# A change to a kernel

A Trainium2 kernel in Tile. Each change is traced through the code before it is run; then its result is given, and at the end why.

## The inputs

From the reference program:

~~~python
kernel_name = 'mk_conv_seq_d2_conv_nchw64_00641c'
def setup_inputs(seed: int = 0):
    np.random.seed(seed)
    _w = jnp.asarray
    def _rec_inputs():
        import jax
        import jax.numpy as jnp
        _gk = jax.random.key(seed)
        x = -0.0005207 + 1.001 * jax.random.normal(jax.random.fold_in(_gk, 1), (8, 64, 64, 64), jnp.float32)
        return x
    x = _rec_inputs()
    def _L0_conv_setup():
        import jax, jax.numpy as jnp
        import numpy as np
        B, C, H, W = (8, 64, 64, 64)
        C8 = C // 8
        key = jax.random.key(seed)
        ks = jax.random.split(key, 4)
        x = jax.random.normal(ks[0], (B, C, H, W), dtype=jnp.float32)
        Wf = jax.random.normal(ks[1], (C8, C), dtype=jnp.float32) * (1.0 / np.sqrt(C))
        Wg = jax.random.normal(ks[2], (C8, C), dtype=jnp.float32) * (1.0 / np.sqrt(C))
        Wh = jax.random.normal(ks[3], (C, C), dtype=jnp.float32) * (1.0 / np.sqrt(C))
        bf = jnp.zeros((C8,), dtype=jnp.float32)
        bg = jnp.zeros((C8,), dtype=jnp.float32)
        bh = jnp.zeros((C,), dtype=jnp.float32)
        return {'x': x, 'Wf': Wf, 'bf': bf, 'Wg': Wg, 'bg': bg, 'Wh': Wh, 'bh': bh}
    _L0_conv_all = _L0_conv_setup()
    _L0_conv_in = {k: v for k, v in _L0_conv_all.items() if k in ('Wf', 'bf', 'Wg', 'bg', 'Wh', 'bh', )}
    del _L0_conv_all
    def _L1_conv_setup():
        import jax, jax.numpy as jnp
        import numpy as np
        GROUPS = 8
        EPS = 1e-05
        def group_norm(x, gamma, beta):
            b, c, h, w = x.shape
            xg = x.reshape(b, GROUPS, c // GROUPS, h, w)
            mu = jnp.mean(xg, axis=(2, 3, 4), keepdims=True)
            var = jnp.mean((xg - mu) ** 2, axis=(2, 3, 4), keepdims=True)
            xn = ((xg - mu) * jax.lax.rsqrt(var + EPS)).reshape(b, c, h, w)
            return xn * gamma[None, :, None, None] + beta[None, :, None, None]
        key = jax.random.key(seed)
        ks = jax.random.split(key, 4)
        b, c, h, w = (4, 64, 64, 64)
        x = jax.random.normal(ks[0], (b, c, h, w), dtype=jnp.float32)
        gamma = jnp.ones((c,), dtype=jnp.float32)
        beta = jnp.zeros((c,), dtype=jnp.float32)
        w_qkv = jax.random.normal(ks[1], (3 * c, c), dtype=jnp.float32) * (1.0 / np.sqrt(c))
        b_qkv = jnp.zeros((3 * c,), dtype=jnp.float32)
        w_proj = jax.random.normal(ks[2], (c, c), dtype=jnp.float32) * (1.0 / np.sqrt(c))
        b_proj = jnp.zeros((c,), dtype=jnp.float32)
        return {'x': x, 'gamma': gamma, 'beta': beta, 'w_qkv': w_qkv, 'b_qkv': b_qkv, 'w_proj': w_proj, 'b_proj': b_proj}
    _L1_conv_all = _L1_conv_setup()
    _L1_conv_in = {k: v for k, v in _L1_conv_all.items() if k in ('gamma', 'beta', 'w_qkv', 'b_qkv', 'w_proj', 'b_proj', )}
    del _L1_conv_all
    return {
        "x": x,
        "L0_conv_Wf": _L0_conv_in["Wf"],
        "L0_conv_bf": _L0_conv_in["bf"],
        "L0_conv_Wg": _L0_conv_in["Wg"],
        "L0_conv_bg": _L0_conv_in["bg"],
        "L0_conv_Wh": _L0_conv_in["Wh"],
        "L0_conv_bh": _L0_conv_in["bh"],
        "L1_conv_gamma": _L1_conv_in["gamma"],
        "L1_conv_beta": _L1_conv_in["beta"],
        "L1_conv_w_qkv": _L1_conv_in["w_qkv"],
        "L1_conv_b_qkv": _L1_conv_in["b_qkv"],
        "L1_conv_w_proj": _L1_conv_in["w_proj"],
        "L1_conv_b_proj": _L1_conv_in["b_proj"],
    }
~~~

## The kernel

This version passes the check below. Parts that the changes do not touch are left out, as marked.

~~~python
from contextlib import ExitStack
import concourse.bass as bass
import concourse.tile as tile
from concourse import mybir
from concourse.bass import ds, ts
from concourse.masks import make_identity
from concourse._compat import with_exitstack
F32 = mybir.dt.float32
F32R = mybir.dt.float32r
I32 = mybir.dt.int32
AF = mybir.ActivationFunctionType
ALU = mybir.AluOpType
AX = mybir.AxisListType
PSUM = bass.MemoryType.PSUM
GROUPS = 8
EPS = 1e-5
CW = 512
P = 128
# ... lines 19 to 23 left out
def kernel_body(
    ctx: ExitStack,
    tc: tile.TileContext,
    x: bass.AP,
    WfT: bass.AP,
    bf: bass.AP,
    WgT: bass.AP,
    bg: bass.AP,
    WhT: bass.AP,
    bh: bass.AP,
    gamma: bass.AP,
    beta: bass.AP,
    WqkvT: bass.AP,
    bqkv: bass.AP,
    WpT: bass.AP,
    bp: bass.AP,
    out: bass.AP,
):
    nc = tc.nc
    args = (x, WfT, bf, WgT, bg, WhT, bh, gamma, beta, WqkvT, bqkv, WpT, bp, out)
    flag = ctx.enter_context(tc.tile_pool(name="flag", bufs=1))
    n_bad = flag.tile([1, 1], I32, name="n_bad")
    fast_path(tc, n_bad, *args)
    reg = nc.values_load(n_bad[0:1, 0:1], min_val=0, max_val=2 * P)
    with tc.If(reg > 0):
        general_path(tc, *args)
@with_exitstack
def fast_path(
    ctx, tc, n_bad, x, WfT, bf, WgT, bg, WhT, bh, gamma, beta, WqkvT, bqkv, WpT, bp, out
):
    nc = tc.nc
    B, C, N = x.shape
    C8 = WfT.shape[1]
    NH = N // 2
    NC = NH // CW
    NT = NH // P
    TPC = CW // P
    GS = C // GROUPS
    const = ctx.enter_context(tc.tile_pool(name="const", bufs=1))
    xpool = ctx.enter_context(tc.tile_pool(name="xpool", bufs=3))
    proj = ctx.enter_context(tc.tile_pool(name="proj", bufs=1))
    ppool = ctx.enter_context(tc.tile_pool(name="ppool", bufs=6))
# ... lines 66 to 73 stand in the diff
        if tensor_last is not None:
            tc.add_manual_dep(
                made.ins,
                tensor_last.name,
                mybir.DependencyInfo(mybir.DependencyClass.NoSync, mybir.DependencyReason.DATA),
                reason="order",
            )
        tensor_last = made.ins
    def matmul(*args, **kwargs):
        in_order(nc.tensor.matmul(*args, **kwargs))
    x_tiles = {}
    def load_x(b):
        t = xpool.tile([P, NH], F32, tag="x", name=f"x_{b}")
        for k in range(2):
            for h in range(2):
                nc.sync.dma_start(
                    t[ts(h, C), ts(k, NH // 2)], x[b, :, ds(h * NH + k * (NH // 2), NH // 2)]
                )
        x_tiles[b] = t
    def both(name, src):
        t = const.tile([P, 1], F32, name=name)
        for h in range(2):
            nc.gpsimd.dma_start(t[ts(h, C), :], column(src))
        return t
    def twice(name, src):
        t = const.tile([P, C], F32, name=name)
        for h in range(2):
            nc.gpsimd.dma_start(t[ts(h, C), :], src)
        return t
    load_x(0)
    w1 = const.tile([P, 2, C8], F32, name="w1")
    fgb = const.tile([P, 1], F32, name="fgb")
    for h in range(2):
        for i, (w, bias) in enumerate(((WfT, bf), (WgT, bg))):
            nc.scalar.dma_start(w1[ts(h, C), i, :], w)
            nc.gpsimd.dma_start(
                fgb[ts(2 * h + i, 4 * C8), :], bias.unsqueeze(0).broadcast_to([4, C8])
            )
    wfg = const.tile([P, 2, 4, C8], F32, name="wfg")
    nc.vector.tensor_copy(wfg, w1.unsqueeze(2).broadcast_to([P, 2, 4, C8]))
    wfg = wfg.rearrange("p i s c -> p (i s c)")
    lane, low = const.tile([P, 1], I32, name="lane"), const.tile([P, 1], I32, name="low")
# ... lines 116 to 127 left out
    ident = const.tile([P, P], F32, name="ident")
    make_identity(nc, ident)
    ones = const.tile([P, C], F32, name="ones")
    nc.vector.memset(ones, 1.0)
    gavg = const.tile([P, 2, GROUPS, GS], F32, name="gavg")
    nc.gpsimd.memset(gavg, 0.5 / GS)
    for h in range(2):
        for half in range(2):
            rows = gavg[ts(half, C), h, :, :]
            nc.gpsimd.affine_select(
                out=rows, in_=rows, compare_op=ALU.is_ge, fill=0.0,
                base=0, pattern=[[-GS, GROUPS], [0, GS]], channel_multiplier=1,
            )
            nc.gpsimd.affine_select(
                out=rows, in_=rows, compare_op=ALU.is_ge, fill=0.0,
                base=GS - 1, pattern=[[GS, GROUPS], [0, GS]], channel_multiplier=-1,
            )
    gavg = gavg.rearrange("p h g s -> p (h g s)")
    QP = 2 * CW // P
    stash = const.tile([P, (2 * B * NC - 1) * QP], F32, name="stash")
    recips = [dram.tile([P, QP], F32, name=f"recips_{i}") for i in range(2 * B * NC)]
    k1 = {}
    def layer1_constants():
        wqk = const.tile([P, 2, C], F32, name="wqk")
        for h in range(2):
            nc.gpsimd.dma_start(
                wqk[ts(h, C), :, :], WqkvT[:, 0 : 2 * C].rearrange("m (i c) -> m i c", i=2)
            )
        wp = twice("wp", WpT)
        wv = const.tile([C, C], F32, name="wv")
        nc.gpsimd.dma_start(wv, WqkvT[:, 2 * C : 3 * C])
        qkb = const.tile([P, 2], F32, name="qkb")
        for h in range(2):
            for i in range(2):
                nc.gpsimd.dma_start(
                    qkb[ts(h, C), i : i + 1], column(bqkv[ds(C if i != h else 0, C)])
                )
        vb = both("vb", bqkv[2 * C : 3 * C])
        pb = both("pb", bp)
        gam = both("gam", gamma)
        bet = both("bet", beta)
        wvt = const.tile([C, 2, C], F32, name="wvt")
# ... lines 170 to 188 stand in the diff
                    matmul(
                        t2[rows, h, i : i + 1], wqk[rows, i ^ h, :], bet[rows, :],
                        start=True, stop=True,
                    )
                matmul(t2[rows, h, 2:3], wvp[rows, :], bet[rows, :], start=True, stop=False)
                matmul(t2[rows, h, 2:3], wp[rows, :], vb[rows, :], start=False, stop=True)
            for h in range(2):
                rows = ts(h, C)
                nc.vector.tensor_add(qkb[rows, :], t2[rows, h, 0:2], qkb[rows, :])
                nc.vector.tensor_add(pb[rows, :], t2[rows, h, 2:3], pb[rows, :])
        return [transposed, product, biases]
    class Attention:
        def __init__(self, b):
            self.b, self.name = b, f"l{self.kind}_{b}"
        def own(self, dtype):
# ... lines 204 to 210 stand in the diff
                        matmul(
                            ps[ts(m, C), h, ts(t, C)], src[ts(h, C), ds(t * P + m * C, C)],
                            w[ts(h, C), :], start=True, stop=True,
                        )
            self.copy_values(
                self.vt[:, :, ts(c, TPC), :],
                ps[:, :, 0 : TPC * C].rearrange("k p (t c) -> k p t c", c=C),
# ... lines 218 to 237 stand in the diff
                        what = esum[:, i, h, :] if self.kind == 0 else esum[:, 0, h, ts(i, width)]
                        matmul(
                            z[row : row + 32, 0:width], ones[:, 0:32], what,
                            start=True, stop=True, tile_position=(0, row),
                        )
                nc.scalar.copy(zs, z[:, 0:width])
                for h in range(2):
                    for i in range(2):
# ... lines 246 to 264 stand in the diff
                result()
                bounds(r, 1)
            def result():
                nc.vector.tensor_mul(raw, raw, r)
                self.residual(raw, c)
            if index == 2 * B * NC - 1:
                return (at_once,)
            return sums, reciprocals, result
    class Layer0(Attention):
        kind = 0
# ... lines 275 to 281 stand in the diff
                    fg = self.own(F32R)
                else:
                    fg = proj.tile([P, 2, NH], F32R, tag="fg", name=f"fg_{self.name}")
                    self.vt = proj.tile([P, 2, NT, C], F32, tag="vt", name=f"vt_{self.name}")
                self.f, self.g = fg[:, 0, :], fg[:, 1, :]
                self.st = small.tile(
# ... lines 288 to 294 stand in the diff
                    lambda c=c: self.values(x_tiles[self.b][:, ts(c, CW)], wh, c),
                    True,
                )
                for c in range(NC)
            ]
# ... lines 300 to 306 stand in the diff
                        ps[ts(j, C), h, :], wfg[ts(h, C), :], xt[ts(h, C), ts(2 * k + j, CW)],
                        start=True, stop=True,
                    )
            full = work.tile([P, 2, CW], F32, tag="full", bufs=1, name=f"full_{n}")
            nc.scalar.activation(full, ps, AF.Identity, bias=fgb)
            high = work.tile([P, 2, CW], F32R, tag="high", bufs=1, name=f"high_{n}")
            nc.vector.tensor_copy(high, full)
            split = high
            nc.vector.scalar_tensor_tensor(
                split, high.bitcast(F32), lowmask, full, op0=ALU.mult, op1=ALU.add
            )
            for j in range(2):
                cols = ts(2 * k + j, CW)
                for h in range(2):
                    for p in range(2):
                        rows = ts(2 * h + p, 32)
                        for i, (dst, half) in enumerate(((self.f, h), (self.g, p))):
                            self.sent = nc.sync.dma_start(
# ... lines 325 to 337 stand in the diff
                    acc[0][ts(h, C), :], self.vt[:, p, t, :], e[:, h, :], start=start, stop=stop
                )
        def total(self, raw, acc):
            nc.scalar.copy(raw, acc[0])
        def residual(self, o, c):
            xc = x_tiles[self.b][:, ts(c, CW)]
            nc.vector.scalar_tensor_tensor(xc, o, hb, xc, op0=ALU.add, op1=ALU.add)
            nc.vector.bn_stats(self.st[:, c, :], xc)
    class Layer1(Attention):
        kind = 1
# ... lines 348 to 354 stand in the diff
        def before(self):
            n = self.name
            xns = {}
            mv = small.tile([P, nc.vector.BN_AGGR_DIM], F32, tag="mv", name=f"mv_{n}")
            mu = small.tile([P, 1], F32, tag="mu", name=f"mu_{n}")
            v = small.tile([P, 1], F32, tag="v", name=f"v_{n}")
            self.mu, self.a = mu, small.tile([P, 1], F32, tag="a", name=f"a_{n}")
# ... lines 362 to 375 stand in the diff
                guess = small.tile([P, 1], I32, tag="guess", name=f"guess_{n}")
                nc.vector.tensor_single_scalar(
                    guess, ve.bitcast(I32), 1, op=ALU.logical_shift_right
                )
                nc.vector.tensor_scalar(
                    guess, guess, -1.0, float(0x5F3759DF), op0=ALU.mult, op1=ALU.add
                )
                y = guess.bitcast(F32)
                w = small.tile([P, 1], F32, tag="w", name=f"w_{n}")
                for i in range(4):
                    nc.vector.scalar_tensor_tensor(w, y, y, ve, op0=ALU.mult, op1=ALU.mult)
                    nc.vector.tensor_scalar(w, w, -0.5, 1.5, op0=ALU.mult, op1=ALU.add)
# ... lines 388 to 394 stand in the diff
                )
# ... lines 396 to 402 stand in the diff
                units += [
                    (s - 3, lambda c=c: normal(c), False),
                    (s, begin if c == 0 else lambda c=c: self.project(c, xns[c]), True),
                    (s + 2, lambda c=c: self.values(xns[c], k1["wvp"], c), True),
# ... lines 407 to 413 stand in the diff
                        ps[ts(h ^ i, C), h, :], k1["wqk"][ts(h, C), i, :], xn[ts(h, C), :],
                        start=True, stop=True,
                    )
            cols = ts(c, CW)
            for h in range(2):
                nc.scalar.activation(
                    self.parts[:, h, cols], ps[:, h, :], AF.Identity,
                    bias=k1["qkb"][:, h : h + 1],
                )
                nc.sync.dma_start(
                    self.parts[ts(h, C), 2, cols], self.parts[ts(1 - h, C), h, cols]
                )
        def scores(self, ps, t, p, c):
            for m in range(2):
                for h in range(2):
                    matmul(
                        ps[ts(m, C), h, :],
                        self.parts[ts(h, C), 2 if p == h else 1 - h, ds(t * P + m * C, C)],
                        self.parts[ts(h, C), h, ts(c, CW)], start=True, stop=True,
                    )
        def weigh(self, acc, e, t, p, start, stop):
            for m in range(2):
                for h in range(2):
                    matmul(
                        acc[m][ts(h, C), :], self.vt[ts(m, C), p, t, :], e[ts(m, C), h, :],
                        start=start, stop=stop,
                    )
        def total(self, raw, acc):
            nc.vector.tensor_copy(raw, acc[0])
            return nc.vector.tensor_add(raw, acc[1], raw)
        def residual(self, o, c):
            nc.vector.scalar_tensor_tensor(
                o, o, k1["pb"], x_tiles[self.b][:, ts(c, CW)], op0=ALU.add, op1=ALU.add
            )
            for h in range(2):
                nc.sync.dma_start(out[self.b, :, ds(h * NH + c * CW, CW)], o[ts(h, C), :])
            if c == NC - 1 and self.b + 3 < B:
                load_x(self.b + 3)
    layers0 = [Layer0(b) for b in range(B)]
    layers1 = [Layer1(b, lambda b=b: layers0[b].st) for b in range(B)]
    order = [layers0[0]]
    for b in range(1, B):
        order += [layers0[b], layers1[b - 1]]
    order.append(layers1[B - 1])
# ... lines 458 to 470 stand in the diff
                later.remove(u)
                taken = taken or u[3]
        return due, taken
    for _, u, _ in layers0[0].before():
        u()
    makes = layer1_constants()
    with tc.issue_after(layers0[0].sent.ins):
        for b in (1, 2):
            load_x(b)
    for i, u in enumerate(makes):
        at_step(NT + 2 + 2 * i, u)
    for i, at in enumerate(order):
        if i > 0:
            where = max(k for k in range(i) if order[k].kind == 1 or k == min(i, 2) - 1)
            for s, u, buffer in at.before():
                at_step(where * NC * NT + s, u, buffer)
    ready = []
    acc = esum = first = None
    def weigh(i, j, e, now):
        nonlocal acc, esum, first
        at, c = seq[i]
# ... lines 492 to 500 stand in the diff
            return
        if t == 0:
            first = e
# ... lines 504 to 554 stand in the diff
        )
        least = small.tile([P, 1], F32, tag="least", name=f"least_{i}")
        nc.vector.tensor_reduce(least, ok, axis=AX.X, op=ALU.min)
        nc.vector.tensor_scalar(bad[:, i : i + 1], least, -1.0, 1.0, op0=ALU.mult, op1=ALU.add)
    bounds(stash, 0)
    while later:
        later.pop(0)[2]()
    matmul(bad_ps, bad[:, 0:1], ones[:, 0:1], start=True, stop=False)
    matmul(bad_ps, bad[:, 1:2], ones[:, 0:1], start=False, stop=True)
    nc.vector.tensor_copy(n_bad, bad_ps)
@with_exitstack
def general_path(
    ctx, tc, x, WfT, bf, WgT, bg, WhT, bh, gamma, beta, WqkvT, bqkv, WpT, bp, out
):
    nc = tc.nc
    B, C, N = x.shape
    C8 = WfT.shape[1]
    NT = N // P
    NC = N // CW
    GS = C // GROUPS
    NR = 4
    NH = N // 2
    const = ctx.enter_context(tc.tile_pool(name="g_const", bufs=1))
    xpool = ctx.enter_context(tc.tile_pool(name="g_xpool", bufs=1))
    ppool = ctx.enter_context(tc.tile_pool(name="g_ppool", bufs=3))
    work = ctx.enter_context(tc.tile_pool(name="g_work", bufs=2))
    small = ctx.enter_context(tc.tile_pool(name="g_small", bufs=2))
    ps_s = ctx.enter_context(tc.tile_pool(name="g_ps_s", bufs=3, space=PSUM))
    ps_a = ctx.enter_context(tc.tile_pool(name="g_ps_a", bufs=2, space=PSUM))
    wf = const.tile([C, P], F32, name="wf")
    wg = const.tile([C, P], F32, name="wg")
    fb = const.tile([P, 1], F32, name="fb")
    gb = const.tile([P, 1], F32, name="gb")
    for t in (wf, wg, fb, gb):
        nc.vector.memset(t, 0.0)
    for r in range(NR):
        nc.gpsimd.affine_select(
            out=gb, in_=gb, compare_op=ALU.not_equal, fill=1.0,
            base=-(32 * r + C8), pattern=[[0, 1]], channel_multiplier=1,
        )
    for r in range(NR):
        nc.sync.dma_start(wf[:, ds(32 * r, C8)], WfT)
# ... lines 597 to 638 left out
    t0 = ps_s.tile([P, 2, CW], F32, tag="s", name="pbe_ps")
    nc.tensor.matmul(t0[:C, 0, 0:1], wp, vb, start=True, stop=True)
    nc.vector.tensor_add(pbe, t0[:C, 0, 0:1], pb)
# ... lines 642 to 649 left out
    for i in range(2):
        t = const.tile([P, NT, P], F32, name=f"vt_{i}")
        nc.gpsimd.memset(t[:, :, C:P], 1.0)
        vts.append(t)
    def values_t(vt, src, w, c, name):
        ps = ps_s.tile([P, 2, CW], F32, tag="s", name=name)
# ... lines 656 to 661 left out
    def shift_rows(mx, rows, name):
        negm = small.tile([P, NT], F32, tag="negm", name=f"negm_{name}")
        nc.vector.tensor_reduce(negm, mx, axis=AX.X, op=ALU.max, negate=True)
        ps = ps_s.tile([P, 2, CW], F32, tag="s", name=f"negm_ps_{name}")
        nc.tensor.transpose(ps[:NT, 0, 0:P], negm, ident)
        row = small.tile([NT, P], F32, tag="negr", name=f"negr_{name}")
        nc.vector.tensor_copy(row, ps[:NT, 0, 0:P])
        for r in rows:
            nc.sync.dma_start(r.rearrange("o (t p) -> o t p", p=P), row)
    def normalised(acc, name):
        rden = work.tile([C, CW], F32, tag="rden", name=f"rden_{name}")
        nc.vector.reciprocal(rden, acc[C:P, :])
        o = work.tile([C, CW], F32, tag="o", name=f"o_{name}")
        nc.vector.tensor_mul(o, acc[0:C, :], rden)
        return o
    class Layer0:
        kind = 0
        scale = 1.0
        def __init__(self, xt, vt):
            self.x, self.vt, self.name = xt, vt, "g0"
            self.chunks = [0, 2, 4, 6, 1, 3, 5, 7]
            self.keys = [
                ((2 * h) * (NT // NR) + t, (2 * h + 1) * (NT // NR) + t)
                for t in range(NT // NR)
                for h in range(NR // 2)
            ]
        def before(self):
            self.mx = small.tile([P, NT, NC // 2], F32, tag="mx", name=f"mx_{self.name}")
            yield from (lambda c=c: self.project(c) for c in range(NC))
            yield from (
                lambda i=i, k=k: self.piece(i, k) for i in range(NT) for k in range(NC // 2)
            )
            rows = [f_sb[ds(32 * r + C8, 1), :] for r in range(NR)]
            yield lambda: shift_rows(self.mx, rows, self.name)
        def project(self, c):
            xc = self.x[:, ts(c, CW)]
            ps = ps_s.tile([P, 2, CW], F32, tag="s", name=f"fg_{self.name}_{c}")
# ... lines 699 to 705 left out
            values_t(self.vt, xc, wh, c, f"h_{self.name}_{c}")
        def piece(self, i, k):
            ps = ps_s.tile([P, 2, CW], F32, tag="s", name=f"p1_{self.name}_{i}_{k}")
            for h in range(2):
                c = self.chunks[2 * k + h]
                rows = ds(32 * (c // 2), C8)
                nc.tensor.matmul(
                    ps[:, h, :], f_sb[rows, ts(i, P)], g_sb[rows, ts(c % 2, CW)],
# ... lines 714 to 716 left out
        def scores(self, ps_ap, j, ib):
            r, t = divmod(j, NT // NR)
            rows = ds(32 * r, C8 + 1)
            nc.tensor.matmul(
                ps_ap, g_sb[rows, ts(t, P)], f_sb[rows, ts(ib, CW)], start=True, stop=True
            )
        def finish(self, acc, ib):
            o = normalised(acc, f"{self.name}_{ib}")
            xc = self.x[:, ts(ib, CW)]
            nc.vector.scalar_tensor_tensor(xc, o, hb, xc, op0=ALU.add, op1=ALU.add)
            return None
    class Layer1:
        kind = 1
        scale = C**-0.5
        keys = [(2 * p, 2 * p + 1) for p in range(NT // 2)]
        def __init__(self, xt, vt, out):
            self.x, self.vt, self.out, self.name = xt, vt, out, "g1"
        def before(self):
            self.mx = small.tile([P, NT, NC // 2], F32, tag="mx", name=f"mx_{self.name}")
            yield self.statistics
            yield from (lambda c=c: self.project(c) for c in range(NC))
            yield from (
                lambda i=i, k=k: self.piece(i, k) for i in range(NT) for k in range(NC // 2)
            )
            yield lambda: shift_rows(self.mx, [q_sb[C : C + 1, :]], self.name)
        def statistics(self):
            n = self.name
            xt = self.x
            st = small.tile([C, NC, nc.vector.BN_STATS_DIM], F32, tag="st", name=f"st_{n}")
            for c in range(NC):
                nc.vector.bn_stats(st[:, c, :], xt[:, ts(c, CW)])
            mv = small.tile([C, nc.vector.BN_AGGR_DIM], F32, tag="mv", name=f"mv_{n}")
            nc.vector.bn_aggr(mv, st)
            ps = ps_s.tile([P, 2, CW], F32, tag="s", name=f"gn_{n}")
            nc.tensor.matmul(ps[:C, 0, 0:1], gavg, mv[:, 0:1], start=True, stop=True)
            self.mu = small.tile([C, 1], F32, tag="mu", name=f"mu_{n}")
            nc.vector.tensor_copy(self.mu, ps[:C, 0, 0:1])
            d = small.tile([C, 1], F32, tag="d", name=f"d_{n}")
            nc.vector.tensor_sub(d, mv[:, 0:1], self.mu)
            v = small.tile([C, 1], F32, tag="v", name=f"v_{n}")
            nc.vector.scalar_tensor_tensor(v, d, d, mv[:, 1:2], op0=ALU.mult, op1=ALU.add)
            nc.tensor.matmul(ps[:C, 1, 0:1], gavg, v, start=True, stop=True)
            sd = small.tile([C, 1], F32, tag="sd", name=f"sd_{n}")
            nc.vector.tensor_scalar_add(sd, ps[:C, 1, 0:1], EPS)
            nc.scalar.activation(sd, sd, AF.Sqrt)
            rs = small.tile([C, 1], F32, tag="rs", name=f"rs_{n}")
            nc.vector.reciprocal(rs, sd)
            self.a = small.tile([C, 1], F32, tag="a", name=f"a_{n}")
            nc.vector.tensor_mul(self.a, rs, gam)
        def project(self, c):
            n = f"{self.name}_{c}"
            xn = work.tile([C, CW], F32, tag="xn", name=f"xn_{n}")
            nc.vector.tensor_scalar(
                xn, self.x[:, ts(c, CW)], self.mu, self.a,
                op0=ALU.subtract, op1=ALU.mult,
            )
            nc.vector.tensor_scalar_add(xn, xn, bet)
            ps = ps_s.tile([P, 2, CW], F32, tag="s", name=f"qk_{n}")
            nc.tensor.matmul(ps[:, 0, :], wq, xn, start=True, stop=True)
            nc.tensor.matmul(ps[:, 1, :], wk, xn, start=True, stop=True)
# ... lines 777 to 783 left out
            if c >= NC // 2:
                nc.vector.tensor_scalar_add(
                    k_hi[C:P, ts(c - NC // 2, CW)], ps[C:P, 1, :], kb[C:P, :]
                )
            values_t(self.vt, xn, wv, c, f"v_{n}")
        def piece(self, i, k):
            ps = ps_s.tile([P, 2, CW], F32, tag="s", name=f"p1_{self.name}_{i}_{k}")
# ... lines 791 to 797 left out
        def scores(self, ps_ap, j, ib):
            nc.tensor.matmul(
                ps_ap, k_sb[:, ts(j, P)], q_sb[:, ts(ib, CW)], start=True, stop=True
            )
        def finish(self, acc, ib):
            o = normalised(acc, f"{self.name}_{ib}")
            def projection():
                n = f"{self.name}_{ib}"
                ps = ps_s.tile([P, 2, CW], F32, tag="s", name=f"pr_{n}")
                nc.tensor.matmul(ps[:C, 0, :], wp, o, start=True, stop=True)
                y = work.tile([C, CW], F32, tag="y", name=f"y_{n}")
                nc.vector.scalar_tensor_tensor(
                    y, ps[:C, 0, :], pbe, self.x[:, ts(ib, CW)],
                    op0=ALU.add, op1=ALU.add,
                )
                nc.sync.dma_start(self.out[:, ts(ib, CW)], y)
            return projection
    def pass_two(at):
        late = None
        ready = None
        acc = None
        def weigh(ib, p, e):
            nonlocal acc, late
            if p == 0:
                acc = ps_a.tile([P, CW], F32, tag="a", name=f"acc_{at.name}_{ib}")
            last = len(at.keys) - 1
            for h in range(2):
                nc.tensor.matmul(
                    acc, at.vt[:, at.keys[p][h], :], e[:, h, :],
                    start=(p == 0 and h == 0), stop=(p == last and h == 1),
                )
            if p == last:
                late = at.finish(acc, ib)
        for s in range(NC * len(at.keys)):
            ib, p = divmod(s, len(at.keys))
            ps = ps_s.tile([P, 2, CW], F32, tag="s", name=f"p2_{at.name}_{s}")
            for h in range(2):
                at.scores(ps[:, h, :], at.keys[p][h], ib)
            e = ppool.tile([P, 2, CW], F32, tag="e", name=f"e_{at.name}_{s}")
            nc.scalar.activation(e, ps, AF.Exp, scale=at.scale)
            if ready is not None:
                weigh(*ready)
            ready = (ib, p, e)
            if late is not None and p == 5:
                late()
                late = None
        weigh(*ready)
        if late is not None:
            late()
    with tc.For_i(0, B) as b:
        xt = xpool.tile([C, N], F32, tag="x", name="g_x")
        nc.sync.dma_start(xt, x[ds(b, 1), :, :].rearrange("o c n -> (o c) n"))
        for at in (
            Layer0(xt, vts[0]),
            Layer1(xt, vts[1], out[ds(b, 1), :, :].rearrange("o c n -> (o c) n")),
        ):
            for u in at.before():
                u()
            pass_two(at)
def kernel(**inputs):
# ... lines 858 to 863 left out
    b, c, h, w = a["x"].shape
# ... lines 865 to 881 left out
    for name, v in laid:
        v = _np.ascontiguousarray(v)
        arrays[f"in_{name}_dram"] = v
        args.append(
            nc.dram_tensor(
                f"in_{name}_dram", v.shape, _mybir.dt.from_np(v.dtype), kind="ExternalInput"
            ).ap()
        )
    args.append(
        nc.dram_tensor("out_0_dram", (b, c, h * w), F32, kind="ExternalOutput").ap()
# ... lines 892 to 896 left out
~~~

## The check

Each version is built for the chip and then run in the instruction-level simulator with its race detector on. The run must end, and the outputs must be finite and agree with the reference within bounds. A version can fail by a data race, a semaphore race, a deadlock, NaN or inf, wrong values, a read of memory that it has not written, or a refusal by the build. The simulator fills memory that was never written with NaN and refuses most reads of bytes that still belong to an earlier tile. Tile gives a tile its slot at its first write; tiles of one tag take their slots in the order in which the code first writes them, while other ready work may be reordered; a deadlock over slots is found when the kernel is built. The race detector takes semaphore waits and drains, with what follows from them, as order. Queue order serves between TensorE's matmuls and transposes, except in the row-tile case below; on another engine it does not order a compute instruction's write after an earlier compute instruction's read, whatever the distance. It also counts as data races, when nothing orders them, two engines on one PSUM bank and 32-partition quadrant, reads included; two matmuls from different row tiles of one tiling mode into one bank and quadrant; and two Pool instructions in which different Q7 cores both read or both write the same 16 partitions, the cores being counted from each operand's start partition. A wait on an engine's compute instruction covers its earlier compute instructions. Most reads of SBUF or PSUM bytes last written under another tensor's name are refused, padding included.

## Change 1, to the kernel above

~~~diff
--- before.py
+++ after.py
@@ -66,8 +66,18 @@
     work = ctx.enter_context(tc.tile_pool(name="work", bufs=2))
     small = ctx.enter_context(tc.tile_pool(name="small", bufs=2))
     dram = ctx.enter_context(tc.tile_pool(name="dram", bufs=1, space=bass.MemoryType.DRAM))
-    ps_s = ctx.enter_context(tc.tile_pool(name="ps_s", bufs=3, space=PSUM))
-    ps_a = ctx.enter_context(tc.tile_pool(name="ps_a", bufs=2, space=PSUM))
+    psum = ctx.enter_context(tc.tile_pool(name="psum", bufs=1, space=PSUM))
+    banks = psum.tile([P, 8, CW], F32, name="banks")
+    pairs = [banks[:, 2 * k + 1 : 2 * k + 3, :] for k in range(3)]
+    outer = (0, 7)
+    turn = 0
+    lent = None
+    def pair():
+        nonlocal turn
+        if lent is not None:
+            return pairs[lent]
+        turn += 1
+        return pairs[turn % 3]
     tensor_last = None
     def in_order(made):
         nonlocal tensor_last
@@ -170,19 +180,19 @@
         wvp = const.tile([P, C], F32, name="wvp")
         k1.update(wqk=wqk, qkb=qkb, gam=gam, pb=pb, wvp=wvp)
         def transposed():
-            t0 = ps_s.tile([P, 2, CW], F32, tag="s", name="c_ps0")
+            t0 = pair()
             in_order(nc.tensor.transpose(t0[:C, 0, 0:C], wv, ident[0:C, 0:C]))
             for h in range(2):
                 nc.vector.tensor_copy(wvt[:, h, :], t0[:C, 0, 0:C])
         def product():
-            t1 = ps_s.tile([P, 2, CW], F32, tag="s", name="c_ps1")
+            t1 = pair()
             matmul(
                 t1[:, 0, 0:C], wvt.rearrange("m h c -> m (h c)"), wp[0:C, :],
                 start=True, stop=True,
             )
             nc.vector.tensor_copy(wvp, t1[:, 0, 0:C])
         def biases():
-            t2 = ps_s.tile([P, 2, CW], F32, tag="s", name="c_ps2")
+            t2 = pair()
             for h in range(2):
                 rows = ts(h, C)
                 for i in range(2):
@@ -204,7 +214,7 @@
             self.vt = proj.tile([P, 2, NT, C], F32, tag="v1", bufs=2, name=f"v1_{self.name}")
             return proj.tile([P, 3, NH], dtype, tag="kq", bufs=2, name=f"kq_{self.name}")
         def values(self, src, w, c):
-            ps = ps_s.tile([P, 2, CW], F32, tag="s", name=f"v_{self.name}_{c}")
+            ps = pair()
             for t in range(TPC):
                 for m in range(2):
                     for h in range(2):
@@ -218,20 +228,20 @@
             )
         def finish(self, acc, esum, c, index):
             n = f"{self.name}_{c}"
-            raw = work.tile([P, CW], F32, tag="raw", name=f"raw_{n}")
+            raw = work.tile([P, CW], F32, tag="raw", bufs=4, name=f"raw_{n}")
             copied = self.total(raw, acc)
-            zt = small.tile([P, 2, QP], F32, tag="zt", name=f"zt_{n}")
+            zt = small.tile([P, 2, QP], F32, tag="zt", bufs=5, name=f"zt_{n}")
             width = CW if self.kind == 0 else CW // 2
             if self.kind == 1:
                 with tc.issue_after(copied.ins):
                     nc.vector.tensor_add(esum[:, 0], esum[:, 0], esum[:, 1])
-            r = work.tile([P, CW], F32, tag="r", name=f"r_{n}")
+            r = None
             def sums(spare):
-                if spare:
-                    z = ps_a.tile([P, CW], F32, tag="a", name=f"z_{n}")
+                if spare is not None:
+                    z = banks[:, spare, :]
                 else:
-                    z = ps_s.tile([P, 2, CW], F32, tag="s", name=f"z_{n}")[:, 0, :]
-                zs = work.tile([P, CW], F32, tag="zs", name=f"zs_{n}")[:, 0:width]
+                    z = pair()[:, 0, :]
+                zs = work.tile([P, CW], F32, tag="zs", bufs=1, name=f"zs_{n}")[:, 0:width]
                 for h in range(2):
                     for i in range(2):
                         row = 32 * (2 * h + i)
@@ -246,19 +256,24 @@
                         row = 32 * (2 * h + i)
                         dst = zt[ts(h, C), i, :] if self.kind == 0 else zt[row : row + 32, 0, :]
                         nc.sync.dma_start(dst, zs[row : row + 1, :])
+            def broadcast():
+                nonlocal r
+                r = work.tile([P, CW], F32, tag="r", name=f"r_{n}")
             def reciprocals():
                 zh = zt[:, 0, :]
                 if self.kind == 0:
                     nc.vector.tensor_add(zh, zh, zt[:, 1, :])
                 rt = stash[:, ts(index, QP)]
                 nc.vector.reciprocal(rt, zh)
+                broadcast()
                 dealt = recips[index]
                 nc.sync.dma_start(dealt, rt)
                 for h in range(2):
                     row = dealt[ts(h, C), :].rearrange("p e -> (p e)")
                     nc.sync.dma_start(r[ts(h, C), :], row.partition_broadcast(C))
             def at_once():
-                z = ps_s.tile([P, 2, CW], F32, tag="s", name=f"z_{n}")[:, 0, :]
+                broadcast()
+                z = pair()[:, 0, :]
                 for h in range(2):
                     matmul(z[ts(h, C), :], ones, esum[:, 0, h, :], start=True, stop=True)
                 nc.vector.reciprocal(r, z)
@@ -275,7 +290,6 @@
         copy_values = staticmethod(nc.vector.tensor_copy)
         scale = 1.0
         banks = 1
-        group = 3
         def before(self):
             def begin():
                 if self.b == 1:
@@ -288,7 +302,7 @@
                     [P, NC, nc.vector.BN_STATS_DIM], F32, tag="st", name=f"st_{self.name}"
                 )
                 self.project(0)
-            at = (12, 28) if self.b == 1 else (2, 25)
+            at = (12, 28) if self.b == 1 else (17, 26)
             return [(at[0], begin, True), (at[1], lambda: self.project(1), True)] + [
                 (
                     (34, 36, 42, 44)[c],
@@ -300,7 +314,7 @@
         def project(self, k):
             n = f"{self.name}_{k}"
             xt = x_tiles[self.b]
-            ps = ps_s.tile([P, 2, CW], F32, tag="s", name=f"fg_{n}")
+            ps = pair()
             for j in range(2):
                 for h in range(2):
                     matmul(
@@ -325,13 +339,11 @@
                                 dst[rows, cols].bitcast(F32),
                                 split[ts(2 * j + i, 32), half, :].bitcast(F32),
                             )
-        def scores(self, ps, t, p, c):
-            for h in range(2):
-                rows = ts(2 * h + p, 32)
-                matmul(
-                    ps[:, h, :], self.g[rows, ts(t, P)], self.f[rows, ts(c, CW)],
-                    start=True, stop=True,
-                )
+        def scores(self, ps, t, p, h, c):
+            rows = ts(2 * h + p, 32)
+            matmul(
+                ps, self.g[rows, ts(t, P)], self.f[rows, ts(c, CW)], start=True, stop=True
+            )
         def weigh(self, acc, e, t, p, start, stop):
             for h in range(2):
                 matmul(
@@ -348,7 +360,6 @@
         copy_values = staticmethod(nc.vector.tensor_copy)
         scale = C**-0.5
         banks = 2
-        group = 2
         def __init__(self, b, st):
             super().__init__(b)
             self.st = st
@@ -362,14 +373,14 @@
             def channels():
                 nc.vector.bn_aggr(mv, self.st())
             def means():
-                ps = ps_s.tile([P, 2, CW], F32, tag="s", name=f"gm_{n}")
+                ps = pair()
                 matmul(ps[:, 0, 0:1], gavg, mv[:, 0:1], start=True, stop=True)
                 nc.vector.tensor_copy(mu, ps[:, 0, 0:1])
                 d = small.tile([P, 1], F32, tag="d", name=f"d_{n}")
                 nc.vector.tensor_sub(d, mv[:, 0:1], mu)
                 nc.vector.scalar_tensor_tensor(v, d, d, mv[:, 1:2], op0=ALU.mult, op1=ALU.add)
             def deviations():
-                ps = ps_s.tile([P, 2, CW], F32, tag="s", name=f"gv_{n}")
+                ps = pair()
                 matmul(ps[:, 0, 0:1], gavg, v, start=True, stop=True)
                 ve = small.tile([P, 1], F32, tag="ve", name=f"ve_{n}")
                 nc.vector.tensor_scalar_add(ve, ps[:, 0, 0:1], EPS)
@@ -388,7 +399,7 @@
                     nc.vector.tensor_mul(y, y, w)
                 nc.vector.tensor_mul(self.a, y, k1["gam"])
             def normal(c):
-                xns[c] = work.tile([P, CW], F32, tag="xn", name=f"xn_{n}_{c}")
+                xns[c] = work.tile([P, CW], F32, tag="xn", bufs=1, name=f"xn_{n}_{c}")
                 nc.vector.tensor_scalar(
                     xns[c], x_tiles[self.b][:, ts(c, CW)], mu, self.a,
                     op0=ALU.subtract, op1=ALU.mult,
@@ -396,7 +407,7 @@
             def begin():
                 self.parts = self.own(F32)
                 self.project(0, xns[0])
-            at = [16, 20, 24]
+            at = [18, 21, 24] if self.b == 0 else [16, 20, 24]
             units = [(at[0], channels, False), (at[1], means, True), (at[2], deviations, True)]
             for c in range(NC):
                 s = 30 + 8 * c
@@ -407,7 +418,7 @@
                 ]
             return units
         def project(self, c, xn):
-            ps = ps_s.tile([P, 2, CW], F32, tag="s", name=f"qk_{self.name}_{c}")
+            ps = pair()
             for i in range(2):
                 for h in range(2):
                     matmul(
@@ -458,13 +469,14 @@
     seq = [(at, c) for at in order for c in range(NC)]
     later = []
     count = 0
-    def at_step(s, work_, buffer=True):
+    PAIR, BANK = 1, 2
+    def at_step(s, work_, takes=PAIR):
         nonlocal count
-        later.append((s, count, work_, buffer))
+        later.append((s, count, work_, takes))
         later.sort(key=lambda u: u[:2])
         count += 1
     def take(s):
-        due, taken = [], False
+        due, taken = [], 0
         for u in [u for u in later if u[0] <= s]:
             if not (u[3] and taken):
                 due.append(u)
@@ -492,9 +504,7 @@
         t, p = divmod(j, 2)
         n = f"{at.name}_{c}"
         if j == 0:
-            acc = [
-                ps_a.tile([P, CW], F32, tag="a", name=f"acc_{n}_{m}") for m in range(at.banks)
-            ]
+            acc = [banks[:, outer[(c + m) % 2 if at.kind == 0 else m], :] for m in range(at.banks)]
             esum = work.tile([P, 2, 2, CW], F32, tag="esum", name=f"esum_{n}")
         at.weigh(acc, e[:, p], t, p, j == 0, j == 2 * NT - 1)
         if p == 0:
@@ -504,51 +514,116 @@
         else:
             nc.vector.tensor_add(esum, first if t == 1 else esum, e)
         if t == NT - 1:
-            delay, spare = (5, False) if at.kind == 1 else (7, True)
-            if c == NC - 1:
-                spare = i + 1 < len(seq) and seq[i + 1][0].kind == 0
-            elif at.kind == 1 and c == NC - 2 and i + 2 < len(seq) and seq[i + 2][0].kind == 0:
-                delay = NT
-            works = at.finish(acc, esum, c, i)
-            if len(works) == 1:
-                at_step(now, works[0])
-                return
-            sums, reciprocals, result = works
-            at_step(now + delay, lambda: sums(spare), not spare)
-            wait = 4 if i + 1 < len(seq) and seq[i + 1][0].kind == 0 else 3
-            at_step(now + delay + wait, reciprocals, False)
-            at_step(now + delay + 2 * wait, result, False)
-    for i, (at, c) in enumerate(seq):
-        j = 0
-        while j < 2 * NT:
-            due, taken = take(i * NT + (j + at.group) // 2 - 1)
-            blocks = range(j, min(j + (2 if taken else at.group), 2 * NT))
-            group = []
-            for j in blocks:
-                t, p = divmod(j, 2)
-                ps = ps_s.tile([P, 2, CW], F32, tag="s", name=f"s_{at.name}_{c}_{j}")
-                at.scores(ps, t, p, c)
-                group.append((j, ps))
+            finished(i, now)
+    def finished(i, now):
+        nonlocal closed
+        at, c = seq[i]
+        closed = max(closed, 1)
+        next_kind = seq[i + 1][0].kind if i + 1 < len(seq) else 1
+        works = at.finish(acc, esum, c, i)
+        if len(works) == 1:
+            at_step(now, works[0])
+            return
+        sums, reciprocals, result = works
+        delay = 7 if at.kind == 0 else 5
+        if at.kind == 1 and c == NC - 2 and i + 2 < len(seq) and seq[i + 2][0].kind == 0:
+            delay = NT
+        spare = None
+        if next_kind == 0:
+            spare = outer[c % 2 if at.kind == 0 else 1]
+        if at.kind == 1 and c < NC - 1:
+            spare = None
+        at_step(now + delay, lambda: sums(spare), PAIR if spare is None else BANK)
+        layer1 = (i // NC + 1) * NC * NT
+        if at.kind == 0 and at.b > 0 and c < NC - 1:
+            when = layer1 + 1 + 2 * c
+            steps = (when, when + 3)
+        else:
+            wait = 4 if next_kind == 0 else 3
+            steps = (now + delay + wait, now + delay + 2 * wait)
+        at_step(steps[0], reciprocals, 0)
+        at_step(steps[1], result, 0)
+    closed = 1
+    def ended():
+        nonlocal ready, closed
+        closed = max(closed - 1, 0)
+        for u in due:
+            u[2]()
+            if u[3] == BANK:
+                closed = 1
+        for r in ready:
+            weigh(*r, now)
+        ready = new
+    i = 0
+    while i < len(seq):
+        at, c = seq[i]
+        if at.kind == 1:
+            for j in range(0, 2 * NT, 2):
+                now = i * NT + j // 2
+                due, taken = take(now)
+                t = j // 2
+                new = []
+                both_ps = [pair(), pair()]
+                for p in range(2):
+                    at.scores(both_ps[p], t, p, c)
+                e = ppool.tile([P, 2, 2, CW], F32, tag="e", name=f"e_{at.name}_{c}_{t}")
+                for p in range(2):
+                    nc.scalar.activation(e[:, p], both_ps[p], AF.Exp, scale=at.scale)
+                    new.append((i, j + p, e))
+                ended()
+            i += 1
+            continue
+        last = next(k for k in range(i, len(seq) + 1) if k == len(seq) or seq[k][0].kind == 1)
+        units = [
+            (k, t, p, h)
+            for k in range(i, last) for t in range(NT) for p in range(2) for h in range(2)
+        ]
+        u = 0
+        while u < len(units):
+            k, t = units[u][:2]
+            now = k * NT + t
+            due, taken = take(now + 1)
+            if any(j == 0 for _, j, _ in ready):
+                closed = max(closed, 1)
+            free = outer[1]
+            if ready:
+                free = outer[(ready[-1][0] + 1) % 2]
+                if seq[ready[-1][0]][0].kind == 1:
+                    closed = 1
+            room = list(range(1, 7))
+            if closed == 0 and taken != BANK:
+                room = sorted(room + [free])
+            if taken == PAIR:
+                lent = 0 if room[-1] == 7 else 2
+                room = [r for r in room if r not in (2 * lent + 1, 2 * lent + 2)]
+            group = list(zip(units[u : u + len(room)], room))
+            u += len(group)
+            for (k, t, p, h), bank in group:
+                seq[k][0].scores(banks[:, bank, :], t, p, h, seq[k][1])
             new = []
-            for j, ps in group:
-                t, p = divmod(j, 2)
-                if p == 0:
+            while group:
+                (k, t, p, h), bank = group[0]
+                first_ = 2 * p + h
+                n_ = min(4 - first_, len(group))
+                at, c = seq[k]
+                if first_ == 0:
                     e = ppool.tile([P, 2, 2, CW], F32, tag="e", name=f"e_{at.name}_{c}_{t}")
-                nc.scalar.activation(e[:, p], ps, AF.Exp, scale=at.scale)
-                new.append((i, j, e))
-            j = blocks[-1] + 1
-            now = i * NT + j // 2 - 1
-            for u in due:
-                u[2]()
-            for r in ready:
-                weigh(*r, now)
-            ready = new
+                nc.scalar.activation(
+                    e.rearrange("k p h n -> k (p h) n")[:, first_ : first_ + n_, :],
+                    banks[:, bank : bank + n_, :], AF.Exp, scale=at.scale,
+                )
+                new += [(k, 2 * t + p, e) for (k, t, p, h), _ in group[:n_] if h == 1]
+                group = group[n_:]
+            ended()
+            lent = None
+        i = last
+    now = len(seq) * NT
     for r in ready:
-        weigh(*r, len(seq) * NT)
+        weigh(*r, now)
     bad = const.tile([P, 2], F32, name="bad")
-    bad_ps = ps_a.tile([P, CW], F32, tag="a", name="bad_ps")[0:1, 0:1]
+    bad_ps = banks[0:1, 0, 0:1]
     def bounds(recip, i):
-        ok = work.tile(list(recip.shape), F32, tag="zs", name=f"ok_{i}")
+        ok = work.tile(list(recip.shape), F32, tag="zs", bufs=1, name=f"ok_{i}")
         nc.vector.tensor_scalar(ok, recip, 1.0 / SUM_MAX, None, op0=ALU.is_ge)
         nc.vector.scalar_tensor_tensor(
             ok, recip, 1.0 / SUM_MIN, ok, op0=ALU.is_le, op1=ALU.mult
~~~

### Trace

1. The hunks in order.
   - Pools `ps_s` and `ps_a` become one tile `banks` [P, 8, 512] fp32. `pairs` are banks 1-2, 3-4 and 5-6, and `outer` is (0, 7).
   - Helper matmuls take `pair()`.
   - `raw` has 4 buffers, `zt` 5, `zs` and `xn` 1. `r` is created in `broadcast()`, and `spare` becomes a bank number.
   - Start steps move: Layer0 to (17, 26), Layer1 with b=0 to [18, 21, 24].
   - Layer0 `scores` writes one bank per unit.
   - `take` knows PAIR and BANK. `finished` sets steps and banks.
   - The main loop has a Layer1 form and a Layer0 form, the latter with groups over 4 to 7 banks.
   - `bad_ps` is bank 0.

2. Space. PSUM: 8 × 2 KiB = 16 KiB, the whole partition; before it was 3·2+2 = 8 banks. SBUF: `raw` grows by 2 × 2 KiB, `zs` and `xn` shrink by 2 KiB each, and `zt` gains 3 × 64 B before padding. Growth is negligible. `ok` on the stash has (64-1)·8 = 504 columns, under the 512 of `zs`.

3. Names. Do the class attributes `banks = 1` and `banks = 2` hide the tile inside `finish`? Methods do not see class scope, so `banks[:, spare, :]` is the tile, and `at.banks` is the count. `closed`, `ready`, `new`, `due`, `now` and `lent` are locals of `fast_path`, bound before `ended` or `pair` reads them. `u` inside `ended` is its own local, so the unit index survives. `nonlocal r` binds to the `r = None` of `finish`. True as `takes` equals PAIR.

4. Layer0 groups. First trip: `closed` = 1, room 1..6, six units. (t0; p0h0..p1h1) goes to banks 1-4 and t1 p0 to banks 5-6. Activations: `first_`=0, n=4, banks 1:5; then n=2, banks 5:7, into a new `e`. The next group starts at p=1, `first_`=2, n=2, and completes the same `e`. Entries enter `new` only at h==1, when both halves are written. With free 0 and PAIR, `lent`=2 and room is 0..4. With free 7, `lent`=0 and room is 3..7. With neither, room is 1..4. Every room is contiguous, so each slice `bank : bank + n_` covers exactly scored banks. At most 2048 fp32 are read, below the 4K PSUM free limit in the Trainium skill's "ScalarE: Activation LUTs".

5. Can a score overwrite a live accumulator? Accumulator c sits in outer[c%2]. `free` is outer[(ready[-1][0]+1)%2], and since NC = 4, index parity equals c parity. Crossing from k to k+1 with j==0 in `ready`: `closed` ≥ 1, so free stays out. In `ended`, `closed` drops to 0 and `finished`, which also emits `total`, sets it to 1. If the group ends with only h0 of k+1, `ready` holds k alone. A score may then use outer[k+1], but it is activated before the first `weigh` of k+1. At a Layer1 to Layer0 change, `ready` of kind 1 forces `closed` = 1. The live bank is never in the room.

6. Can z hit something live? For Layer0, `spare` = outer[c%2], at finish+7; c+1 uses the other bank and c+2 starts at about +16. BANK keeps free out of that group's room. Layer1 c=3 before Layer0 takes bank 7 at +5 while c=0 accumulates in bank 0. Layer0 c=3 before Layer1 has next_kind 1 and takes a pair. Layer1 c<3 gets `spare = None`. All are disjoint from live sums.

7. Pairs. While `lent` is set, each call returns one pair outside the room, and each PAIR work calls `pair()` once. In Layer1 the two score pairs are activated before `ended` runs the works. Works with takes 0 or False (`channels`, `normal`, `reciprocals`, `result`) call none. The old contents of any pair have been read in program order by then.

8. Could `reciprocals` run before a postponed `sums`? Region 0 pair works at 12, 18, 20, 22, 28, 34, 36, 42, 44; sums at 23, 39, 56. Each group advances at least one step, so 23 slips by about one, against a reciprocal at 27. Region 1: 21, 23, 24 and 38, 39, 40 also have one each. In a Layer1 region, up to step 40: 7, 17, 20, 21, 24, 26, 30, 32, 34, 36, 37, 38, 40, one per step, against a gap of 3. Order holds.

9. Deferred Layer0 work, b>0. With S the start of the next Layer1, c=0,1,2 have reciprocals at S+1, 3, 5 and results at S+4, 6, 8. c=3 has sums S+7, reciprocal S+10, result S+13. `raw`: four live, and Layer1 c=0 asks for the next at S+16. `zt`: three live out of five. `r`: c0 ends at 4 before c2 starts at 5; c2 ends at 8 before c3 at 10. No slot is asked for before its holder's last reader is emitted.

10. Does statistics work read too soon? `channels` for the following image is at S+16, after the last `bn_stats` at S+13; the next Layer0 makes its `st` at S+17, after that read. L1_0: L0_0 c=3 finishes near 64 or 65, its result is at most about 80, and `channels` is at 82. `x_3` is loaded by the c=3 residual in region 3 at about step 13, and its Layer0 begins in region 4.

11. `esum` (two buffers). Layer1 c=2 delays sums by NT. They become due at relative step 0 of Layer0, and the first group takes them. `esum` of two chunks later is first written at t==1, afterwards. `xn` with one buffer: `values` at 32 precedes `normal` at 35, likewise 40 before 43; slips are about one step. `zs` with one buffer is always consumed by the DMAs emitted right after it.

12. Bank conflicts and row tiles. Layer0 scores of row tiles 2h+p each fill a whole bank once per group. The next TensorE writer of that bank waits for the ScalarE read, which waited for the matmul. `weigh` into a bank formerly scored has the same read between. Helper matmuls keep one row tile per bank. Cross-engine use in one tensor is tracked per bank by Tile. As the Trainium skill's "PSUM — Partial Sum Buffer" states, `first_mm` clears only the bank it writes × quadrants, and no bank holds two open groups.

13. End. L1_7 c=2 has its reciprocal at 1008+8, inside the loop, so all 63 stash parts exist before `bounds(stash, 0)`. `at_once` is drained with `lent` None. `bad_ps` in bank 0 follows the read of that accumulator.

14. Forecast: no fault followed. The riskiest access is the score written into the idle outer bank; the `closed` counter and `taken != BANK` keep it off live sums, and bank dependencies order it. Left-out lines leave a small doubt.

Verdict before the run: it passes the check (chance of passing: 83 in 100).

### Result

The version passed the check. It also gave the right result on a Trainium2 chip.

## Why change 1 passed

A near version read memory that it had not written, or went out of bounds:

~~~text
RuntimeError: Attempt to read data for sbuf tensor st_l0_0_200 (id: 22) accessed memory that's partially uninitialized
~~~

From that version to this one:

~~~diff
--- before.py
+++ after.py
@@ -408,5 +408,5 @@
                 self.parts = self.own(F32)
                 self.project(0, xns[0])
-            at = [16, 20, 24]
+            at = [18, 21, 24] if self.b == 0 else [16, 20, 24]
             units = [(at[0], channels, False), (at[1], means, True), (at[2], deviations, True)]
             for c in range(NC):
~~~

The tightest place is the first image's statistics. `channels` runs `nc.vector.bn_aggr(mv, self.st())` on the tile whose last quarter `nc.vector.bn_stats(self.st[:, c, :], xc)` fills in the c=3 `result`.

Layer0 b=0 is not deferred (`at.b > 0` fails), so with `delay` 7 and `wait` 4 its `result` is queued for finish + 15. The group that weighs the last unit starts within six units of the boundary, so its `now` is 64 or 65 and `result` falls at 79 or 80.

Layer1 b=0 counts from 64. With 16, `channels` is queued for 80. `later.sort(key=lambda u: u[:2])` breaks a tie by `count`, and `channels` was queued before the loop, so at 80 it goes first and reads a tile with three of four chunks written.

The near version's message fits: `st_l0_0` is "partially uninitialized". That its group started at 65 is likely, not printed. With 18, `channels` is at 82, after either value. The ordering rule comes from the code; the refusal of unwritten bytes comes from the check and the message. Later images keep 16: their c=3 `result` is at 13 of the Layer1 region.

The trace in hindsight. One clause is false: step 12 says that no bank holds two open groups, but `weigh` accumulates into `ts(0, C)` and `ts(1, C)` of one accumulator bank at the same time. Those two groups lie in different quadrants, and `first_mm` clears per bank and quadrant, so neither clears the other and the conclusion stands. Step 10 decided it: finish at 64 or 65, `result` at most 80, `channels` at 82. It did not mention the tie-break by `count`, which makes the old value 80 fatal. Step 8's slips of "about one" were estimates rather than a full run of the groups. The pass settles those for the simulator, along with the slot order of steps 9 and 11 and the bank rotation of steps 5 to 7; the chip run gave the right result as well.

To carry over. When a change regroups steps of a hand-scheduled kernel, recompute the latest step of each producer against its consumer's fixed step, including which of the two runs first on a tie.
